# A change to a kernel

A Trainium2 kernel in raw Bass. Each change is traced through the code before it is run; then its result is given, and at the end why.

## The inputs

From the reference program:

~~~python
kernel_name = 'mk_seq_preln_d1_jaxref_r8_167e5a'
~~~

The reference program's inputs, by name, type and shape:

~~~text
L0_attn_x: float32 [2, 1024, 128]
L0_attn_Wq: float32 [128, 128]
L0_attn_bq: float32 [128]
L0_attn_Wk: float32 [128, 128]
L0_attn_bk: float32 [128]
L0_attn_Wv: float32 [128, 128]
L0_attn_bv: float32 [128]
L0_attn_Wo: float32 [128, 128]
L0_attn_bo: float32 [128]
L0_attn_rel_emb: float32 [32, 16]
L0_ffn_router_w: float32 [8, 128]
L0_ffn_router_b: float32 [8]
L0_ffn_w1: float32 [8, 128, 512]
L0_ffn_b1: float32 [8, 512]
L0_ffn_w2: float32 [8, 512, 128]
L0_ffn_b2: float32 [8, 128]
L0_ffn_gamma: float32 [128]
L0_ffn_beta: float32 [128]
~~~

## The kernel

This version passes the check below. Parts that the changes do not touch are left out, as marked.

~~~python
from contextlib import ExitStack
import numpy as np
import concourse.bass as bass
from concourse import mybir
F32 = mybir.dt.float32
BF16 = mybir.dt.bfloat16
FP16 = mybir.dt.float16
ALU = mybir.AluOpType
ACT = mybir.ActivationFunctionType
AX = mybir.AxisListType
B, N, D, H, HD = 2, 1024, 128, 16, 8
F = 512
NBUCKET, MAXDIST = 32, 128
SCALE = float(HD) ** -0.5
EPS = 1e-5
TILES = B * N // 128
TPB = N // 128
HG = 4
GPB = H // HG
G = B * GPB
NPART = 3
HP = HG // 2
KS = (NPART * 2 + 1) * HD
MROW = KS
KST = MROW + 2
IC = 512
# ... lines 27 to 33 left out
STEPS = [(ic, jb) for ic in range(N // IC) for jb in range(4 * (ic + 1))]
NSTEP = len(STEPS)
FIRST_STEP = {ic: STEPS.index((ic, 0)) for ic in range(N // IC)}
# ... lines 37 to 39 left out
def s_units():
    out = []
    for ib in range(TPB):
        if ib >= 2:
            w = (ib - 1) * 128
            pieces = [(0, min(w, 512), 0)] + ([(512, w - 512, 1)] if w > 512 else [])
            for j0, pw, piece in pieces:
                nh = min(HP, 512 // pw)
                for q0 in range(0, HP, nh):
                    for e in range(2):
                        out.append(("far", ib, [2 * q + e for q in range(q0, q0 + nh)], j0, pw, piece))
        for e in range(2):
            out.append(("near", ib, [2 * q + e for q in range(HP)]))
# ... lines 53 to 59 left out
NSM = 3
JOBS = list(range(NU))
SPLIT = {SPLIT0: 0, NU - 2: 1}
# ... lines 63 to 90 left out
def slot_of(times, at):
    return next((s, pos) for c, s, pos in times if c > at)
def slot_times():
    times, t = [], 0.0
    for s in range(NSTEP):
        ic, jb = STEPS[(s + 1) % NSTEP]
        half = step_cols(ic, jb)[1] + 200 + (420 if near_cols(ic, jb) else 0)
        for pos, cost in enumerate((half, half, 4.2 * step_cols(*STEPS[s])[1])):
# ... lines 99 to 101 left out
def places():
# ... lines 103 to 105 left out
    def put(at, own, k):
        slots.setdefault(slot_of(times, at), []).append((own, k))
    for k in JOBS[:-1]:
        at = t * (S_START + (S_END - S_START) * sum(costs[:k]) / sum(costs[:-1]))
        if at >= t:
            put(at - t, 0, k)
    for k in JOBS[:-1]:
        at = t * (S_START + (S_END - S_START) * sum(costs[:k]) / sum(costs[:-1]))
        if k == M1_BEFORE:
            put(at, 0, NU - 1)
        if at < t:
            put(at, 1, k)
# ... lines 118 to 126 stand in the diff
    slots = {}
    at = [(s, pos) for s in range(FIRST_STEP[1] - 1) for pos in range(3)]
    for k in JOBS:
        if OWN0 + 4 <= k < NU - 1:
            slots.setdefault(at[(k - OWN0 - 4) * len(at) // (NU - 5 - OWN0)], []).append((0, k))
    for k in JOBS:
        if k == M1_BEFORE:
            slots[at[-1]].append((0, NU - 1))
        if k < FIRST0:
            slots[at[-1]].append((1, k))
    at = [(s, pos) for s in range(FIRST_STEP[1] - 1, NSTEP) for pos in range(3)]
    for k in JOBS:
        if FIRST0 <= k < NEXT0:
            slots.setdefault(at[(k - FIRST0) * len(at) // (NEXT0 - FIRST0)], []).append((1, k))
# ... lines 141 to 165 left out
def build(nc, x, early, late, vectors, table, out):
    ctx = ExitStack()
    with ctx:
        def sb(name, shape, dt=F32):
            return ctx.enter_context(nc.sbuf_tensor(name, shape, dt))
        def sem(name):
            return ctx.enter_context(nc.semaphore(name))
# ... lines 173 to 175 left out
        QS = sb("QS", [128, B, 2, NPART, N], BF16)
        QA = sb("QA", [128, 2, 2, HP, IC], BF16)
        KA = sb("KA", [128, 2, 2, HP, IC], BF16)
        TT = sb("TT", [128, GPB, HG, NEARU], FP16)
        NBH = sb("NBH", [128, H, 256], BF16)
        VG = sb("VG", [128, TPB, G, HG, 2 * HD])
        PT = sb("PT", [128, 3, HG, IC])
        OT = sb("OT", [128, G, N])
        FM = sb("FM", [128, TPB, HG, 3])
        NM = sb("NM", [128, 2, 16])
        MC = sb("MC", [128, 2, 4, 2, 2, HP], BF16)
        mrow = sb("mrow", [8, 2, IC], BF16)
        junk = sb("junk", [128, NSM, HG, 256], BF16)
        eps = sb("eps", [128, 1])
# ... lines 190 to 192 left out
        warm = sb("warm", [128, 1])
# ... lines 194 to 199 left out
        late_s = sb("late_s", [128, D + 2 * F])
        wo_s, w1_s = late_s[:, 0:D], late_s[:, D:D + F]
        w2_s = late_s[:, D + F:D + 2 * F].rearrange("p (t d) -> p t d", d=D)
# ... lines 203 to 216 left out
        work = QS[:, :, :, :, :].rearrange("p b q a n -> p (b q a n)").bitcast(F32)
# ... lines 218 to 227 left out
        R = [PT[:, 1, :, :], OT[:, 4:6, :].rearrange("p g (c n) -> p (g c) n", n=IC)]
# ... lines 229 to 233 left out
        SM = ps[:, 4:4 + NSM, :]
        OV = ps[:, 7, :]
        qk_d = nc.dram_tensor("qk_scratch", (2, 2, 2 * G, NPART * HD, HP * IC), BF16, kind="Internal")
# ... lines 237 to 240 left out
        s_early = sem("s_early")
        s_rows = sem("s_rows")
        s_eps = sem("s_eps")
        s_zero = sem("s_zero")
        s_idle = sem("s_idle")
        s_cst = sem("s_cst")
        s_d0 = sem("s_d0")
        s_var = sem("s_var")
        s_sd = sem("s_sd")
        s_xn = sem("s_xn")
        s_tp = sem("s_tp")
        s_xt = sem("s_xt")
        s_q1 = sem("s_q1")
        s_q3 = [[sem(f"s_q3{b}{x}") for x in "qk"] for b in range(B)]
        s_mid = sem("s_mid")
        s_r = sem("s_r")
        s_p0 = sem("s_p0")
        s_p1 = sem("s_p1")
        s_vc = sem("s_vc")
        s_v = sem("s_v")
        s_f = sem("s_f")
        s_fst = [sem(f"s_fst{i}") for i in range(2)]
        s_rev = sem("s_rev")
        s_tl = sem("s_tl")
        s_nbd = sem("s_nbd")
        s_tt = sem("s_tt")
        s_flip = sem("s_flip")
        s_nbh = sem("s_nbh")
        s_qst = [[sem(f"s_qst{b}{c}") for c in range(2)] for b in range(B)]
        s_late = sem("s_late")
        s_xb = sem("s_xb")
        s_ldqk = [[sem(f"s_ldqk{p}{i}") for i in range(2)] for p in range(2)]
        s_ldk = [[sem(f"s_ldk{p}{i}") for i in range(2)] for p in range(2)]
        s_warm = sem("s_warm")
# ... lines 275 to 293 left out
        e_tb = sem("e_tb"); e_xb = sem("e_xb")
        e_z = sem("e_z")
        e_v3 = sem("e_v3"); e_r3 = sem("e_r3")
        e_sc = sem("e_sc")
        e_u = sem("e_u")
        s_p2 = sem("s_p2")
# ... lines 300 to 306 stand in the diff
        SIDE = 2 * G * TILE
        def load_q(eng, g, p, c):
            at = 2 * c * SIDE + 2 * g * TILE
            for e in range(2):
                for u in range(2):
                    r0 = 64 * e + 24 * u
                    eng.dma_start(QA[r0:r0 + 24, p, c, :, :].rearrange("r h n -> r (h n)"),
                                  bass.AP(qk_d, at + e * TILE, [[LINE, NPART * HD], [1, LINE]])
                                  ).then_inc(s_ldqk[p][c], 16)
            for e in range(2):
                eng.dma_start(QA[64 * e + 48:64 * e + KS, p, c, :, :].rearrange("r h n -> r (h n)"),
                              bass.AP(qk_d, at + e * TILE, [[NPART * LINE, HD], [1, LINE]])
                              ).then_inc(s_ldqk[p][c], 16)
        def load_k(eng, g, p, c, done=s_ldqk):
            at = (2 * c + 1) * SIDE + 2 * g * TILE
            for e in range(2):
                eng.dma_start(KA[64 * e:64 * e + 48, p, c, :, :].rearrange("r h n -> r (h n)"),
                              bass.AP(qk_d, at + e * TILE, [[LINE, 2 * HD], [0, NPART], [1, LINE]])
                              ).then_inc(done[p][c], 16)
            for e in range(2):
                eng.dma_start(KA[64 * e + 48:64 * e + KS, p, c, :, :].rearrange("r h n -> r (h n)"),
                              bass.AP(qk_d, at + e * TILE + 2 * HD * LINE, [[LINE, HD], [1, LINE]])
                              ).then_inc(done[p][c], 16)
        @block.sync
        def _(sp):
            xv = x.rearrange("b (t p) d -> p (b t) d", p=128)
            for k in range(2 * B):
                sp.dma_start(X[:, 4 * k:4 * k + 4, :], xv[:, 4 * k:4 * k + 4, :]).then_inc(s_x[k], 16)
            sp.dma_start(rows[:, :, :], bass.AP(vectors.tensor, 0, [[0, 128], [D, 5], [1, D]])).then_inc(s_rows, 16)
            def store(b, c, qk):
                sp.wait_ge(s_q3[b][qk], c + 1)
                at = (2 * c + qk) * SIDE + b * 2 * GPB * TILE
                if qk == 0:
                    for h in range(HP):
                        sp.dma_start(bass.AP(qk_d, at + h * IC, [[NPART * LINE, 64], [LINE, NPART], [1, IC]]),
# ... lines 342 to 352 stand in the diff
                    r0 = 64 * e + MROW
                    sp.dma_start(QA[r0:r0 + 2, p, half, :, :],
                                 mrow[4 * e:4 * e + 4, half, :]).then_inc(s_md[half], 16)
            def gather(g, c0, c1, done):
                b, hg = g // GPB, g % GPB
                num = NUM[:, b * TPB:(b + 1) * TPB, :].rearrange("p t d -> p (t d)")
                for h in range(HG):
                    r0 = 32 * hg + HD * h
                    sp.dma_start(DEN[r0:r0 + HD, b, c0:c1], OT[32 * h + HD:32 * h + 2 * HD, g, c0:c1]).then_inc(done, 16)
                for h in range(HG):
                    r0 = 32 * hg + HD * h
                    sp.dma_start(num[r0:r0 + HD, c0:c1], OT[32 * h:32 * h + HD, g, c0:c1]).then_inc(done, 16)
            sp.wait_ge(s_f, 1)
            sp.dma_start(bass.AP(fr_d, 0, [[H, 128], [128 * H, XC], [1, H]]), Fr[:, :, :]).then_inc(s_fst[0], 16)
            sp.wait_ge(s_f, 2)
# ... lines 368 to 391 stand in the diff
            def load(g, p, sums=()):
                if g:
                    second_half(g + 1, 1 - p)
                move_m(p, 1, g)
                for k in sums[:1]:
# ... lines 397 to 402 stand in the diff
            def second_half(g, p):
                sp.wait_ge(s_str, 2 * NSTEP * (g - 1))
                load_q(sp, g, p, 1)
            for r in range(0, G // 2 - 2):
                for p in range(2):
                    load(2 * r + p, p)
            load(G - 4, 0, sums=(0, 1))
            load(G - 3, 1, sums=(2, 3))
# ... lines 411 to 417 left out
            for c in range(2):
                sp.wait_ge(s_ov, 2 + 2 * (G - 1) + c + 1)
                gather(G - 1, c * IC, (c + 1) * IC, s_g[2 + c])
            ov = out.rearrange("b (t p) d -> p (b t) d", p=128)
            for c in range(4):
                sp.wait_ge(e_u, c + 1)
                sp.dma_start(ov[:, 4 * c:4 * c + 4, :],
                             U[:, c % 2, :].rearrange("p (t d) -> p t d", t=4)).then_inc(e_out[c % 2], 16)
            sp.wait_ge(e_out[0], 32)
            sp.wait_ge(e_out[1], 32)
        @block.gpsimd
        def _(pool):
            def ones(p):
                nc.gpsimd.memset(KA[:, p, :, :, :].rearrange("p c h n -> p (c h n)"), 1.0).then_inc(s_zero, 1)
            def add_bv(b):
                for half in range(2):
                    pool.wait_ge(s_vc, 2 * b + half + 1)
                    v = VG[:, 4 * half:4 * half + 4, b * GPB:(b + 1) * GPB, :, 0:HD].rearrange("p t g h d -> p t (g h) d")
                    bv = rows[:, 0, :].rearrange("p (o x d) -> p o x d", o=1, d=HD)
                    nc.gpsimd.tensor_tensor(v, v, bv.broadcast_to([128, 4, H, HD]), ALU.add).then_inc(s_v, 1)
            def second_batch_norm(k):
# ... lines 439 to 443 left out
                pool.wait_ge(s_p1, 2 * k - 2)
                for t in range(4 * k, 4 * k + 4):
                    last = nc.gpsimd.tensor_scalar(XN[:, t, :], X[:, t, :], mv[:, t, 0:1], rs[:, t:t + 1],
                                                   ALU.subtract, ALU.mult)
                last.then_inc(s_xn, 1)
# ... lines 449 to 467 stand in the diff
                pool.wait_ge(s_r, k + 1)
                nc.gpsimd.tensor_tensor(R[1][:, k, :], R[1][:, k, :], q[:, 0, :], ALU.subtract).then_inc(s_p0, 1)
                pool.wait_ge(s_p0, 2 * k + 1)
                nc.gpsimd.tensor_copy(q[:, 1, :], R[1][:, k, :]).then_inc(s_p0, 1)
                pool.wait_ge(s_p0, 2 * k + 2)
                nc.gpsimd.tensor_tensor(q[:, 2, :], R[1][:, k, :], q[:, 1, :], ALU.subtract).then_inc(s_q3[1][qk], 1)
            add_bv(1)
# ... lines 475 to 487 stand in the diff
            np2 = [1]
            def own(ins):
                np2[0] += 1
                ins.then_inc(s_p2, 1)
                pool.wait_ge(s_p2, np2[0])
            def rstd(c, dst, ready, done, n):
                pool.wait_ge(ready, n)
# ... lines 495 to 517 left out
        def _(act):
            act.dma_start(table_s[:, :], table).then_inc(s_tab, 16)
            act.dma_start(early_s[:, :], early).then_inc(s_early, 16)
            act.wait_ge(s_eps, 1)
            nc.scalar.activation(warm[:, :], eps[:, :], ACT.Sqrt).then_inc(s_warm, 1)
            def turned(b, half):
                act.wait_ge(s_tp, TASK["T", b, half] + 1)
                nc.scalar.copy(xnT[:, b, half * IC:(half + 1) * IC], ps[:, BANK["T", b, half], :]).then_inc(s_xt, 1)
            def first_parts(b, c):
                for qk in range(2):
                    act.wait_ge(s_tp, TASK["QK"[qk], b, c] + 1)
                    nc.scalar.activation(QS[:, b, qk, 0, c * IC:(c + 1) * IC], ps[:, BANK["QK"[qk], b, c], :],
                                         ACT.Identity, bias=cols[:, qk:qk + 1]).then_inc(s_q1, 1)
                    if b:
                        nc.scalar.activation(R[1][:, 2 * c + qk, :], ps[:, BANK["QK"[qk], b, c], :],
                                             ACT.Identity, bias=cols[:, qk:qk + 1]).then_inc(s_r, 1)
            def copy_v(b):
                for half in range(2):
                    act.wait_ge(s_tp, TASK["V", b, half] + 1)
                    nc.scalar.copy(VG[:, 4 * half:4 * half + 4, b * GPB:(b + 1) * GPB, :, 0:HD].rearrange("p t g h d -> p t (g h) d"),
                                   ps[:, BANK["V", b, half], :].rearrange("p (t x d) -> p t x d", t=4, d=HD)
                                   ).then_inc(s_vc, 1)
            def copy_nbh(i):
                act.wait_ge(s_flip, i + 1)
                nc.scalar.copy(NBH[:, :, 32 * i:32 * i + 32],
                               ps[:, FLIP_BANK[i], :].rearrange("p (c h) -> p h c", h=H)).then_inc(s_nbh, 1)
            def deviation(k):
                act.wait_ge(s_var, k + 1)
                nc.scalar.activation(sd[:, 4 * k:4 * k + 4], mv[:, 4 * k:4 * k + 4, 1], ACT.Sqrt,
                                     bias=eps[:, :]).then_inc(s_sd, 1)
            def copy_tt(hg):
                nc.scalar.copy(TT[:, hg, :, :], TL.rearrange("p (u h) -> p h u", h=H)[:, HG * hg:HG * hg + HG, :]).then_inc(s_tt, 1)
# ... lines 550 to 584 stand in the diff
                    act.wait_ge(s_str, 2 * NSTEP * g + 2 * s + q + 1)
                    if q == 0:
                        act.wait_ge(s_pv, NSTEP * g + s + 1)
                    nc.scalar.activation(PT[:, s % 3, 2 * q:2 * q + 2, off:off + w],
                                         ST[:, q, :, off:off + w], ACT.Exp).then_inc(s_exp, 1)
            def sums(g, ic):
# ... lines 591 to 598 stand in the diff
                        exps(g + 1, 0)
                    if s == FIRST_STEP[1] - 1:
                        sums(g, 0)
                    if last:
                        for n in tasks_at(s):
                            task(n)
                sums(g, 1)
# ... lines 606 to 610 left out
                    nc.scalar.copy(tT[:, c % 2, :], bank).then_inc(e_tTs, 1)
                elif kind[0] == "h":
                    f = int(kind[1])
                    act.wait_ge(e_pe["h"], h_count(n))
                    nc.scalar.activation(hidden(c, f), bank, ACT.Relu,
                                         bias=cols[:, 4 + f:5 + f]).then_inc(e_hs, 1)
# ... lines 617 to 623 stand in the diff
                task(n)
        @block.vector
        def _(dve):
            n0 = [0]
            def own(ins):
                n0[0] += 1
                ins.then_inc(s_d0, 1)
                dve.wait_ge(s_d0, n0[0])
            nc.vector.memset(eps[:, :], EPS).then_inc(s_eps, 1)
# ... lines 633 to 645 left out
            def norm(k):
                dve.wait_ge(s_sd, k + 1)
                own(nc.vector.reciprocal(rs[:, 4 * k:4 * k + 4], sd[:, 4 * k:4 * k + 4]))
                for t in range(4 * k, 4 * k + 4):
                    last = nc.vector.tensor_scalar(XN[:, t, :], X[:, t, :], mv[:, t, 0:1], rs[:, t:t + 1],
                                                   ALU.subtract, ALU.mult)
                last.then_inc(s_xn, 1)
            def split(c, qk):
                k = c * 2 + qk
                dve.wait_ge(s_q1, k + 1)
                bank = ps[:, BANK["QK"[qk], 0, c], :]
                q = QS[:, 0, qk, :, c * IC:(c + 1) * IC]
# ... lines 658 to 667 stand in the diff
                dve.wait_ge(s_tp, TASK["F", 0, 0] + 1)
                nc.vector.scalar_tensor_tensor(Fr[:, :, :], got[:, 1, :, :], SCALE, mask[1],
                                               ALU.mult, ALU.add).then_inc(s_f, 1)
                own(nc.vector.scalar_tensor_tensor(Ff[:, :, :], got[:, 0, :, :], SCALE / BSC, mask[0],
                                                   ALU.mult, ALU.add))
                own(nc.vector.tensor_copy(F16[:, 0, :, :], Ff[:, :, :]))
                own(nc.vector.tensor_tensor(Ff[:, :, :], Ff[:, :, :], F16[:, 0, :, :], ALU.subtract))
                nc.vector.tensor_scalar(F16[:, 1, :, :], Ff[:, :, :], LSC, None, ALU.mult).then_inc(s_f, 1)
            def copy_nbh(i):
                dve.wait_ge(s_flip, i + 1)
                nc.vector.tensor_copy(NBH[:, :, 32 * i:32 * i + 32],
                                      ps[:, FLIP_BANK[i], :].rearrange("p (c h) -> p h c", h=H)).then_inc(s_nbd, 1)
            stats0(0)
            norm(0)
# ... lines 682 to 697 stand in the diff
                dve.wait_ge(s_smr, n + 1)
                if u[0] == "m":
                    half = u[1]
                    nc.vector.tensor_copy(mrow[:, half, :], bank.bitcast(BF16)[0:8, 0:IC]).then_inc(s_smf, 1)
                    return
                ib, heads = u[1], u[2]
# ... lines 704 to 708 left out
                else:
                    w = 128 if ib == 0 else 256
                    nb = NBH[:, (g % GPB) * HG:(g % GPB + 1) * HG, :]
# ... lines 712 to 716 left out
                if k in SPLIT:
                    half = SPLIT[k]
                    dve.wait_ge(s_smf, n + NSM + 1)
                    fm = FM[:, 4 * half:4 * half + 4, :, :].rearrange("p i h q -> p (i h) q")
                    nm = NM[:, half, :]
                    m0, m1 = (MC[:, half, :, :, q, :] for q in range(2))
                    v = 4 * g + 2 * half
                    nc.vector.tensor_reduce(nm, fm, AX.X, ALU.max, negate=True).then_inc(s_dm, 1)
                    dve.wait_ge(s_dm, v + 1)
                    nm3 = nm.rearrange("p (i q e) -> p i e q", q=HP, e=2)
                    nc.vector.tensor_copy(m0, nm3).then_inc(s_dm, 1)
                    dve.wait_ge(s_dm, v + 2)
                    nc.vector.tensor_tensor(m1, nm3, m0, ALU.subtract).then_inc(s_ms, 1)
            def invert_first(i):
                if i == 0:
# ... lines 732 to 739 stand in the diff
                    invert_first(RECIP_AFTER.index(k))
            n2 = [0]
            def own2(ins):
                n2[0] += 1
                ins.then_inc(s_d2, 1)
                dve.wait_ge(s_d2, n2[0])
            def invert(c, part, parts):
                w = IC // parts
                if c >= 2:
                    dve.wait_ge(s_g[1], 128 * (GPB - 1))
# ... lines 750 to 772 left out
            def norm2(c):
                dve.wait_ge(e_r2, c + 1)
                for i in range(4):
                    t = 4 * c + i
                    last = nc.vector.tensor_scalar(T2[c][:, i * 128:(i + 1) * 128], X1[:, t, :], mv[:, t, 0:1],
                                                   sd[:, t:t + 1], ALU.subtract, ALU.mult)
# ... lines 779 to 789 left out
            def scaled(c):
# ... lines 791 to 793 left out
                for i in range(4):
                    z, u = (a[:, c % 2, i * 128:(i + 1) * 128] for a in (Z, U))
                    last = nc.vector.scalar_tensor_tensor(u, z, mv[:, 4 * c + i, 0:1], rows[:, 2, :],
                                                          ALU.subtract, ALU.mult)
                last.then_inc(e_sc, 1)
            def finish(c):
# ... lines 800 to 802 left out
                for i in range(4):
                    t, u = 4 * c + i, U[:, c % 2, i * 128:(i + 1) * 128]
                    last = nc.vector.scalar_tensor_tensor(u, u, rs[:, t:t + 1], X1[:, t, :], ALU.mult, ALU.add)
# ... lines 806 to 836 left out
        def _(pe):
# ... lines 838 to 843 left out
            def task_t(b, half):
                pe.wait_ge(s_xn, 2 * b + half + 1)
                for i in range(4):
                    last = nc.tensor.transpose(ps[:, BANK["T", b, half], i * 128:(i + 1) * 128],
                                               XN[:, b * TPB + 4 * half + i, :], idf[:, :])
                last.then_inc(s_tp, 1)
            def task_qk(b, c, qk):
                pe.wait_ge(s_xt, 2 * b + c + 1)
                nc.tensor.matmul(ps[:, BANK["QK"[qk], b, c], :], (wq_s, wk_s)[qk][:, :],
                                 xnT[:, b, c * IC:(c + 1) * IC], start=True, stop=True).then_inc(s_tp, 1)
            def task_v(b, half):
                for i in range(4):
                    j0 = (4 * half + i) * 128
                    last = nc.tensor.matmul(ps[:, BANK["V", b, half], i * 128:(i + 1) * 128],
                                            xnT[:, b, j0:j0 + 128], wv_s[:, :], start=True, stop=True)
                last.then_inc(s_tp, 1)
            def task_qks(b, c):
                for qk in range(2):
# ... lines 862 to 868 stand in the diff
                                 start=True, stop=True).then_inc(s_flip, 1)
            def keep_busy(bank, count):
                for _ in range(count):
                    nc.tensor.matmul(ps[:, bank, :], idle[:, 0:128], idle[:, :], start=True, stop=True)
            pe.wait_ge(s_idle, 1)
# ... lines 874 to 893 stand in the diff
                    bank, half = SM[:, n % NSM, :], u[1]
                    pe.wait_ge(s_smf, n + 1)
                    pe.wait_ge(s_ms, 2 * g + half + 1)
                    for i in range(4):
                        last = nc.tensor.transpose(bank.bitcast(BF16)[0:8, i * 128:(i + 1) * 128],
                                                   MC[:, half, i, :, :, :].rearrange("p e q h -> p (e q h)"), idb[:, :])
# ... lines 900 to 930 left out
            def biases(hg, s):
# ... lines 932 to 934 left out
                for q in range(2 if near else 0):
                    for h in range(2 * q, 2 * q + 2):
                        for c, u0, n in near:
                            for e in range(2):
                                r0 = 64 * c + 32 * e
                                last = nc.tensor.matmul(ST[r0:r0 + 32, q, h % 2, off:off + n], flb[:, 32 * e:32 * e + 32],
                                                        TT[:, hg, h, u0:u0 + n], start=False, stop=True,
                                                        skip_group_check=True)
                    last.then_inc(s_str, 1)
            def values(g, p, s):
# ... lines 945 to 949 left out
                for h in range(HG):
                    last = nc.tensor.matmul(OV[32 * h:32 * h + 2 * HD, off:off + w], VG[:, jb, g, h, :],
# ... lines 952 to 954 left out
            def task(n):
                kind, c = TASKS2[n]
                bank = ps[:, BANKS2[n], :]
                if n == 0:
                    pe.wait_ge(s_late, 16)
# ... lines 960 to 982 left out
                else:
                    def tile_of(i):
                        return ps[:, LAST_BANK + i, 0:128] if c == 3 else bank[:, i * 128:(i + 1) * 128]
                    if c == 3:
                        for ready, count in ((e_x1, 4), (e_z, 3), (e_tTs, 4)):
                            pe.wait_ge(ready, count)
                    order = ([(f, i) for f in range(4) for i in range(4)] if c == 3 else
                             [(f, i) for i in range(4) for f in range(4)])
                    for k, (f, i) in enumerate(order):
# ... lines 992 to 994 left out
                                                w2_s[:, f, :], start=(f == 0), stop=(f == 3), skip_group_check=True)
                last.then_inc(e_pe[kind[0]], 1)
            def group(g, p, load, last=False, first=False):
                def s_units_at(s, pos):
                    for later, k in (SLOTS0 if first else SLOTS).get((s, pos), []):
# ... lines 1000 to 1008 stand in the diff
                        at = (g, p, s + 1)
                    else:
                        at = None if last else (g + 1, 1 - p, 0)
                        if g + 1 < GPB:
                            pe.wait_ge(s_tt, g + 2)
                    if at:
                        scores(*at, 0)
                    s_units_at(s, 0)
                    if at:
                        scores(*at, 1)
                    s_units_at(s, 1)
                    if at:
                        biases(at[0] % GPB, at[2])
                    if s == 0 and g % GPB == 0:
                        pe.wait_ge(s_v, 2 + 2 * (g // GPB))
                        pe.wait_ge(s_zero, 3)
                    values(g, p, s)
                    s_units_at(s, 2)
                    if last:
# ... lines 1028 to 1048 stand in the diff
            nc.tensor.matmul(ps[0:64, 0, 0:64], flb[:, 0:64], flb[:, 0:64], start=True, stop=True).then_inc(s_pv, 3)
            keep_busy(1, 12)
            pe.wait_ge(s_tt, 1)
            for q in range(2):
                scores(0, 0, 0, q)
                job(0, 0, OWN0 + 2 * q)
                job(0, 0, OWN0 + 2 * q + 1)
            biases(0, 0)
            group(0, 0, 1, first=True)
            group(1, 1, 2)
            for r in range(1, G // 2 - 1):
                for p in range(2):
                    group(2 * r + p, p, r + 1 + p)
            group(G - 2, 0, G // 2)
            group(G - 1, 1, 0, last=True)
            for n in range(len(WITHIN), len(TASKS2)):
                if n == len(WITHIN):
                    pe.wait_ge(s_exp, 2 + 2 * NSTEP * G)
                task(n)
def h_count(n):
    return sum(k[0] == "h" for k, _ in TASKS2[:n + 1])
def stage0_tasks():
    order = [("F", 0, 0)]
# ... lines 1072 to 1086 stand in the diff
    large = exact + (np.log(np.maximum(n, 1).astype(np.float32) / np.float32(exact))
                     / np.float32(np.log(MAXDIST / exact)) * np.float32(NBUCKET - exact)).astype(np.int32)
    return np.where(n < exact, np.maximum(n, 0), np.minimum(large, NBUCKET - 1))
def _constants():
    n = np.arange(BW) - 127
# ... lines 1092 to 1108 left out
    return np.stack([oh, ohr], 1), np.stack([mask_hi, mask_rev]).reshape(2 * XC, 128).T, flip
def kernel(L0_attn_x, L0_attn_Wq, L0_attn_bq, L0_attn_Wk, L0_attn_bk, L0_attn_Wv, L0_attn_bv, L0_attn_Wo,
# ... lines 1111 to 1117 left out
    col = lambda v: _np.asarray(v).reshape(-1, D).T
    heads = _np.arange(D).reshape(GPB, HP, 2, HD)
    q_order, k_order = heads.transpose(1, 0, 2, 3).reshape(-1), heads.transpose(0, 2, 3, 1).reshape(-1)
    early = _np.concatenate([_np.asarray(L0_attn_Wq)[q_order].T, _np.asarray(L0_attn_Wk)[k_order].T, _np.asarray(L0_attn_Wv).T,
# ... lines 1122 to 1125 left out
    late = _np.concatenate([_np.asarray(L0_attn_Wo).T, _np.asarray(L0_ffn_w1)[0], w2], axis=1)
# ... lines 1127 to 1131 left out
    arrays = {"x": L0_attn_x, "early": early, "late": late, "vectors": vectors, "table": table}
# ... lines 1133 to 1142 left out
~~~

## The check

Each version is built for the chip and then run in the instruction-level simulator with its race detector on. The run must end, and the outputs must be finite and agree with the reference within bounds. A version can fail by a data race, a semaphore race, a deadlock, NaN or inf, wrong values, a read of memory that it has not written, or a refusal by the build. The simulator fills memory that was never written with NaN and refuses most reads of bytes that still belong to an earlier tile. The race detector takes semaphore waits and drains, with what follows from them, as order. Queue order serves between TensorE's matmuls and transposes, except in the row-tile case below; on another engine it does not order a compute instruction's write after an earlier compute instruction's read, whatever the distance. It also counts as data races, when nothing orders them, two engines on one PSUM bank and 32-partition quadrant, reads included; two matmuls from different row tiles of one tiling mode into one bank and quadrant; and two Pool instructions in which different Q7 cores both read or both write the same 16 partitions, the cores being counted from each operand's start partition. A wait on an engine's compute instruction covers its earlier compute instructions. Most reads of SBUF or PSUM bytes last written under another tensor's name are refused, padding included.

## Change 1, to the kernel above

~~~diff
--- before.py
+++ after.py
@@ -118,9 +118,9 @@
     return slots
 S_START, S_END = 0.04, 1.03
 SLOTS = places()
-T_AT = {2: 0, 4: 1}
-QK_AT = {6: ((0, 0), (0, 1)), 8: ((1, 0), (1, 1))}
-V_AT = {10: 0, 12: 1}
+T_AT = {2: 0, 8: 1}
+QK_AT = {4: 0, 10: 1}
+V_AT = {13: 0, 15: 1}
 RECIP_AFTER = (6, 14, 22, 30)
 OWN0 = 17
 def places0():
@@ -300,7 +300,6 @@
         e_out = [sem(f"e_out{i}") for i in range(2)]
         block = ctx.enter_context(nc.Block())
         LOADED_Q, LOADED_K = 16 * 6, 16 * 4
-        LOADED = LOADED_Q + LOADED_K
         STORED = 16 * (HP + NPART)
         LINE = HP * IC
         TILE = NPART * HD * LINE
@@ -342,11 +341,11 @@
                                      QS[64 * h:64 * h + 64, b, qk, :, c * IC:(c + 1) * IC]).then_inc(s_qst[b][c], 16)
                 else:
                     for a in range(NPART):
-                        sp.dma_start(bass.AP(qk_d, at + a * HD * LINE, [[TILE, 2 * GPB], [IC, HD * HP], [1, IC]]),
-                                     QS[:, b, qk, a, c * IC:(c + 1) * IC]).then_inc(s_qst[b][c], 16)
-            def load_half(g, p, c):
-                load_q(sp, g, p, c)
-                load_k(sp, g, p, c)
+                        store_keys(b, c, a)
+            def store_keys(b, c, a):
+                at = (2 * c + 1) * SIDE + b * 2 * GPB * TILE + a * HD * LINE
+                sp.dma_start(bass.AP(qk_d, at, [[TILE, 2 * GPB], [IC, HD * HP], [1, IC]]),
+                             QS[:, b, 1, a, c * IC:(c + 1) * IC]).then_inc(s_qst[b][c], 16)
             def move_m(p, half, g):
                 sp.wait_ge(s_smf, POS[g, NU - 1 if half else M0] + NSM + 1)
                 for e in range(2):
@@ -368,24 +367,29 @@
             for part in range(2):
                 sp.dma_start(bass.AP(f16_d, part * BW * H, [[H, 128], [128 * H, XC], [1, H]]),
                              F16[:, part, :, :]).then_inc(s_fst[1], 16)
+            def key_part(c, a):
+                ready, count = ((s_q1, 2 * c + 2), (s_mid, 2 * c + 2), (s_q3[0][1], c + 1))[a]
+                sp.wait_ge(ready, count)
+                store_keys(0, c, a)
+            key_part(0, 0)
+            key_part(0, 1)
             store(0, 0, 0)
-            store(0, 0, 1)
+            key_part(0, 2)
             sp.wait_ge(s_qst[0][0], STORED)
             load_q(sp, 0, 0, 0)
+            key_part(1, 0)
             store(0, 1, 0)
-            store(0, 1, 1)
+            key_part(1, 1)
+            key_part(1, 2)
             sp.wait_ge(s_qst[0][1], STORED)
             load_q(sp, 0, 0, 1)
+            load_q(sp, 1, 1, 0)
+            load_q(sp, 1, 1, 1)
             move_m(0, 0, 0)
-            sp.wait_ge(s_zero, 3)
-            load_half(1, 1, 0)
-            load_half(1, 1, 1)
+            sp.dma_start(late_s[:, :], late).then_inc(s_late, 16)
             for c in range(2):
                 for qk in range(2):
                     store(1, c, qk)
-            sp.dma_start(late_s[:, :], late).then_inc(s_late, 16)
-            for c in range(2):
-                sp.wait_ge(s_qst[1][c], STORED)
             def gather_all(g):
                 sp.wait_ge(s_ov, 2 + 2 * (g + 1))
                 gather(g, 0, N, s_g[g // GPB])
@@ -397,6 +401,9 @@
                     gather_all(k)
                 move_m(1 - p, 0, g + 1)
                 sp.wait_ge(s_str, 2 * NSTEP * g + 2 * (FIRST_STEP[1] + 4))
+                if g + 2 == GPB:
+                    for c in range(2):
+                        sp.wait_ge(s_qst[1][c], STORED)
                 load_q(sp, g + 2, p, 0)
                 for k in sums[1:]:
                     gather_all(k)
@@ -449,19 +456,23 @@
             ones(0)
             pool.wait_ge(s_zero, 1)
             nc.gpsimd.memset(mhalf[:, :], -0.5).then_inc(s_p2, 1)
-            for c in range(2):
-                pool.wait_ge(s_mid, 2 * c + 1)
-                q = QS[:, 0, 0, :, c * IC:(c + 1) * IC]
-                nc.gpsimd.tensor_tensor(q[:, 2, :], R[0][:, 2 * c, :], q[:, 1, :], ALU.subtract).then_inc(s_q3[0][0], 1)
+            ones(1)
+            pool.wait_ge(s_zero, 2)
+            nc.gpsimd.memset(VG[:, :, :, :, HD:2 * HD].rearrange("p t g h d -> p (t g h) d"), 1.0).then_inc(s_zero, 1)
+            pool.wait_ge(s_mid, 1)
+            q = QS[:, 0, 0, :, 0:IC]
+            nc.gpsimd.tensor_tensor(q[:, 2, :], R[0][:, 0, :], q[:, 1, :], ALU.subtract).then_inc(s_q3[0][0], 1)
+            pool.wait_ge(s_zero, 3)
+            pool.wait_ge(s_qst[0][0], STORED)
+            load_k(pool, 0, 0, 0, s_ldk)
             pool.wait_ge(s_p2, 1)
             second_batch_norm(2)
             second_batch_norm(3)
-            pool.wait_ge(s_xn, 4)
-            ones(1)
-            pool.wait_ge(s_zero, 2)
-            nc.gpsimd.memset(VG[:, :, :, :, HD:2 * HD].rearrange("p t g h d -> p (t g h) d"), 1.0).then_inc(s_zero, 1)
             pool.wait_ge(s_rows, 16)
             add_bv(0)
+            load_k(pool, 1, 1, 0, s_ldk)
+            pool.wait_ge(s_qst[0][1], STORED)
+            load_k(pool, 1, 1, 1, s_ldk)
             for k in range(4):
                 c, qk = k // 2, k % 2
                 q = QS[:, 1, qk, :, c * IC:(c + 1) * IC]
@@ -475,13 +486,14 @@
             pool.wait_ge(s_xn, 4)
             for t in range(TILES):
                 nc.gpsimd.tensor_tensor(X[:, t, :], X[:, t, :], rows[:, 1, :], ALU.add).then_inc(s_xb, 1)
-            for c in range(2):
-                pool.wait_ge(s_qst[1][c], STORED)
             for g in range(G - 1):
                 p = g % 2
                 if g:
                     pool.wait_ge(s_str, 2 * NSTEP * g)
                     load_k(pool, g + 1, 1 - p, 1, s_ldk)
+                if g + 2 == GPB:
+                    for c in range(2):
+                        pool.wait_ge(s_qst[1][c], STORED)
                 if g + 2 < G:
                     pool.wait_ge(s_str, 2 * NSTEP * g + 2 * (FIRST_STEP[1] + 4))
                     load_k(pool, g + 2, p, 0, s_ldk)
@@ -550,35 +562,31 @@
             deviation(0)
             turned(0, 0)
             deviation(1)
+            act.wait_ge(s_early, 16)
+            first_parts(0, 0)
             act.wait_ge(s_fst[0], 16)
             act.dma_start(rev[:, :], bass.AP(fr_d, 0, [[H, 128], [1, 256 * H]])).then_inc(s_rev, 16)
-            act.wait_ge(s_early, 16)
-            first_parts(0, 0)
-            turned(0, 1)
-            first_parts(0, 1)
-            copy_v(0)
-            act.wait_ge(s_zero, 1)
-            act.wait_ge(s_qst[0][0], STORED)
-            load_k(act, 0, 0, 0)
-            for i in range(0, 8, 2):
-                copy_nbh(i)
-            act.wait_ge(s_qst[0][1], STORED)
-            load_k(act, 0, 0, 1)
             act.wait_ge(s_fst[1], 32)
             for part in range(2):
                 act.dma_start(TL[64 * part:64 * part + 64, :],
                               bass.AP(f16_d, part * BW * H, [[H, 64], [1, NEARU * H]])).then_inc(s_tl, 16)
+            act.wait_ge(s_warm, 1)
+            nc.scalar.activation(warm[:, :], eps[:, :], ACT.Exp).then_inc(s_warm, 1)
+            turned(0, 1)
+            first_parts(0, 1)
+            for i in NBH_ACT:
+                copy_nbh(i)
+            copy_v(0)
             turned(1, 0)
+            act.wait_ge(s_zero, 1)
+            act.wait_ge(s_qst[0][1], STORED)
+            load_k(act, 0, 0, 1)
+            first_parts(1, 0)
             turned(1, 1)
-            first_parts(1, 0)
             act.wait_ge(s_tl, 32)
             copy_tt(0)
             first_parts(1, 1)
             copy_v(1)
-            for hg in range(1, GPB):
-                copy_tt(hg)
-            act.wait_ge(s_warm, 1)
-            nc.scalar.activation(warm[:, :], eps[:, :], ACT.Exp).then_inc(s_warm, 1)
             def exps(g, s):
                 off, w = step_cols(*STEPS[s])
                 for q in range(2):
@@ -591,8 +599,11 @@
                 act.wait_ge(s_pv, NSTEP * g + 3 + (NSTEP if ic else FIRST_STEP[1]))
                 nc.scalar.copy(OT[:, bass.ds(g, 1), ic * IC:(ic + 1) * IC].rearrange("p o n -> p (o n)"),
                                OV[:, :]).then_inc(s_ov, 1)
-            def group(g, last=False):
+            def group(g, last=False, first=False):
                 for s in range(NSTEP):
+                    if first and s == FIRST_STEP[1] - 1:
+                        for hg in range(1, GPB):
+                            copy_tt(hg)
                     if s + 1 < NSTEP:
                         exps(g, s + 1)
                     elif not last:
@@ -617,7 +628,7 @@
             exps(0, 0)
             for r in range(0, G // 2 - 1):
                 for p in range(2):
-                    group(2 * r + p)
+                    group(2 * r + p, first=r + p == 0)
             group(G - 2)
             group(G - 1, last=True)
             for n in range(len(WITHIN), len(TASKS2)):
@@ -658,10 +669,10 @@
                 R_ = R[0][:, k, :]
                 own(nc.vector.scalar_tensor_tensor(R_, bank, cols[:, qk:qk + 1], q[:, 0, :],
                                                    ALU.add, ALU.subtract))
-                mid = nc.vector.tensor_copy(q[:, 1, :], R_).then_inc(s_mid, 1)
-                if qk:
+                nc.vector.tensor_copy(q[:, 1, :], R_).then_inc(s_mid, 1)
+                if k:
                     dve.wait_ge(s_mid, k + 1)
-                    nc.vector.tensor_tensor(q[:, 2, :], R_, q[:, 1, :], ALU.subtract).then_inc(s_q3[0][1], 1)
+                    nc.vector.tensor_tensor(q[:, 2, :], R_, q[:, 1, :], ALU.subtract).then_inc(s_q3[0][qk], 1)
             def bias_table():
                 got = ps[:, BANK["F", 0, 0], 0:2 * XC * H].rearrange("p (a c h) -> p a c h", a=2, c=XC)
                 mask = [mk_s[:, a, :, :].broadcast_to([128, XC, H]) for a in range(2)]
@@ -682,16 +693,17 @@
             dve.wait_ge(s_early, 16)
             bias_table()
             stats0(1)
-            norm(1)
             nc.vector.tensor_copy(idb[:, :], idf[:, :]).then_inc(s_cst, 1)
             nc.vector.tensor_copy(flb[:, :], flp[:, :]).then_inc(s_cst, 1)
-            for c in range(2):
-                for qk in range(2):
-                    split(c, qk)
-            for i in range(1, 8, 2):
-                copy_nbh(i)
+            for qk in range(2):
+                split(0, qk)
+            norm(1)
             for k in range(2, 4):
                 stats0(k)
+            for i in NBH_DVE:
+                copy_nbh(i)
+            for qk in range(2):
+                split(1, qk)
             def unit(g, p, k):
                 u, n = UNITS[k], POS[g, k]
                 bank = SM[:, n % NSM, :]
@@ -732,8 +744,8 @@
                     dve.wait_ge(s_g[0], 128 * GPB)
                 den = DEN[:, 0, 128 * i:128 * i + 128]
                 nc.vector.reciprocal(den, den).then_inc(s_rc, 1)
-            dve.wait_ge(s_nbh, 4)
-            dve.wait_ge(s_nbd, 4)
+            dve.wait_ge(s_nbh, len(NBH_ACT))
+            dve.wait_ge(s_nbd, len(NBH_DVE))
             for g, k in STREAM:
                 unit(g, g % 2, k)
                 if g == G - 1 and k in RECIP_AFTER:
@@ -862,7 +874,7 @@
                     task_qk(b, c, qk)
             def task_flip(i):
                 if FLIP_BANK[i] < 2:
-                    pe.wait_ge(s_vc, 2)
+                    pe.wait_ge(s_xt, FLIP_BANK[i] + 1)
                 if i >= 4:
                     pe.wait_ge(s_nbd if i % 2 else s_nbh, (i - 4) // 2 + 1)
                 nc.tensor.matmul(ps[:, FLIP_BANK[i], :], flb[:, 64:192], rev[:, 512 * i:512 * i + 512],
@@ -874,20 +886,28 @@
             keep_busy(5, 5)
             pe.wait_ge(s_tab, 16)
             task_f()
-            keep_busy(5, 7)
+            keep_busy(5, 2)
             pe.wait_ge(s_early, 16)
             task_t(0, 0)
             task_qks(0, 0)
             task_t(0, 1)
             task_qks(0, 1)
-            task_v(0, 0)
-            task_v(0, 1)
             pe.wait_ge(s_f, 2)
             pe.wait_ge(s_ov, 2)
             pe.wait_ge(s_cst, 2)
             pe.wait_ge(s_rev, 16)
-            for i in range(8):
+            for i in range(4):
                 task_flip(i)
+            pe.wait_ge(s_mid, 2)
+            task_v(0, 0)
+            task_v(0, 1)
+            for i in range(4, 8):
+                task_flip(i)
+            def operands(p, half, n):
+                by_act = (p, half) == (0, 1)
+                pe.wait_ge(s_ldqk[p][half], LOADED_Q * n + (LOADED_K if by_act else 0))
+                if n > 1 or not by_act:
+                    pe.wait_ge(s_ldk[p][half], LOADED_K * (n - by_act))
             def job(g, p, k):
                 u, n = UNITS[k], POS[g, k]
                 if u[0] == "m":
@@ -1000,9 +1020,7 @@
                         if later and last:
                             continue
                         if later and k in HALF_UNITS:
-                            pe.wait_ge(s_ldqk[1 - p][HALF_UNITS[k]], LOADED + LOADED_Q * (load - 1))
-                            if load > 1:
-                                pe.wait_ge(s_ldk[1 - p][HALF_UNITS[k]], LOADED_K * (load - 1))
+                            operands(1 - p, HALF_UNITS[k], load)
                         job(g + later, 1 - p if later else p, k)
                 for s in range(NSTEP):
                     if s + 1 < NSTEP:
@@ -1028,21 +1046,21 @@
                         for n in tasks_at(s):
                             task(n)
             HALF_UNITS = {0: 0, min(k for k, u in enumerate(UNITS) if u[0] != "m" and u[1] >= 4): 1}
-            pe.wait_ge(s_q3[0][1], 2)
-            pe.wait_ge(s_nbh, 4)
-            pe.wait_ge(s_nbd, 4)
-            keep_busy(4, 6)
+            pe.wait_ge(s_mid, 4)
+            pe.wait_ge(s_nbh, len(NBH_ACT))
+            pe.wait_ge(s_nbd, len(NBH_DVE))
             for k in JOBS[:JOBS.index(OWN0)]:
                 if k in T_AT:
                     task_t(1, T_AT[k])
-                for c, qk in QK_AT.get(k, ()):
-                    task_qk(1, c, qk)
+                if k in QK_AT:
+                    pe.wait_ge(s_vc, 2)
+                    task_qks(1, QK_AT[k])
                 if k in V_AT:
                     if k == min(V_AT):
                         pe.wait_ge(s_r, 2)
                     task_v(1, V_AT[k])
                 if k in HALF_UNITS:
-                    pe.wait_ge(s_ldqk[0][HALF_UNITS[k]], LOADED)
+                    operands(0, HALF_UNITS[k], 1)
                 job(0, 0, k)
             pe.wait_ge(s_r, 4)
             pe.wait_ge(s_vc, 4)
@@ -1072,15 +1090,18 @@
     for half in range(2):
         order += [("T", 0, half), ("Q", 0, half), ("K", 0, half)]
     order += [("V", 0, 0), ("V", 0, 1)]
-    order += [("T", 1, 0), ("T", 1, 1), ("Q", 1, 0), ("K", 1, 0), ("Q", 1, 1), ("K", 1, 1), ("V", 1, 0), ("V", 1, 1)]
+    for half in range(2):
+        order += [("T", 1, half), ("Q", 1, half), ("K", 1, half)]
+    order += [("V", 1, 0), ("V", 1, 1)]
     bank = {("F", 0, 0): 6}
     bank.update({("T", 0, 0): 0, ("T", 0, 1): 1, ("Q", 0, 0): 2, ("K", 0, 0): 3, ("Q", 0, 1): 4,
-                 ("K", 0, 1): 5, ("V", 0, 0): 0, ("V", 0, 1): 1,
-                 ("T", 1, 0): 2, ("T", 1, 1): 3, ("Q", 1, 0): 0, ("K", 1, 0): 1, ("Q", 1, 1): 2,
-                 ("K", 1, 1): 3, ("V", 1, 0): 0, ("V", 1, 1): 1})
+                 ("K", 0, 1): 5, ("V", 0, 0): 2, ("V", 0, 1): 3,
+                 ("T", 1, 0): 0, ("T", 1, 1): 1, ("Q", 1, 0): 2, ("K", 1, 0): 3, ("Q", 1, 1): 0,
+                 ("K", 1, 1): 1, ("V", 1, 0): 2, ("V", 1, 1): 3})
     return {t: n for n, t in enumerate(order)}, bank
 TASK, BANK = stage0_tasks()
 FLIP_BANK = [6, 7, 0, 1, 6, 7, 0, 1]
+NBH_ACT, NBH_DVE = (0, 2, 4, 5, 6, 7), (1, 3)
 def _bucket(n):
     n = np.asarray(n)
     exact = NBUCKET // 2
~~~

### Trace

1. Hunks in order.
- `T_AT`/`QK_AT`/`V_AT`: batch 1 tasks at jobs 2, 4, 8, 10, 13, 15.
- `LOADED` goes, `store_keys` splits the key store, and `load_half` goes.
- SP: `key_part` waits on `s_q1`, `s_mid`, `s_q3[0][1]`. Q loads of g=1 move up, and the `s_qst[1]` waits move to `g + 2 == GPB`.
- Pool: both `ones` and the VG memset move up. Only the c=0 query third part stays. Three `load_k` calls go to `s_ldk`.
- ACT: reordered, six flip copies, late `copy_tt(1..3)`.
- DVE: `if k:` makes third parts for k=1,2,3 and increments `s_q3[0][qk]`. The order changes and two flip copies remain.
- PE: flips split around `task_v`, new waits, `operands`.
- Task order and banks: V(0) in 2,3; T(1) in 0,1; Q/K(1,0) in 2,3; Q/K(1,1) in 0,1; V(1) in 2,3.

2. Does the task numbering match the issue order? F=0, T00=1, Q=2, K=3, T01=4, Q=5, K=6, V=7,8, T10=9, QK=10,11, T11=12, QK=13,14, V=15,16. PE issues T at job 2, QK at 4, T at 8, QK at 10, V at 13 and 15, all below `OWN0 = 17`. The sequences are equal.

3. PSUM banks. V(0) overwrites banks 2,3 after `pe.wait_ge(s_mid, 2)`. Each `s_mid` follows an `own` of the bank read, and that read waited on `s_q1`, so both readers have finished. Flips 2,3 in banks 0,1 wait `s_xt` 1 and 2, the reads of T(0,·). Flip 4 (bank 6) waits `s_nbh` 1 = copy 0; flip 5 (bank 7) waits `s_nbd` 1 = copy 1; flip 6 waits `s_nbh` 2 = copy 2; flip 7 waits `s_nbd` 2 = copy 3. T(1,0) and T(1,1) in banks 0,1 come after `s_nbh` 6. Q/K(1,0) wait `s_vc` 2. Q/K(1,1) wait `s_xt` 4 for T's reads. V(1) waits `s_r` 2, covering both ACT reads of banks 2 and 3. SM banks 4,5 need DVE's reads for k=2,3, and `pe.wait_ge(s_mid, 4)` supplies them. No bank is left open.

4. Load counts. Buffer 0, half 0, n=1: `s_ldqk` 96 from SP, `s_ldk` 64 from Pool. Half 1: 96 by SP plus 64 by ACT = 160, no `s_ldk` wait. For n=2: half 0 wants 192 and 128; half 1 wants 256 and 64, matching Pool's g=1 `load_k(2, 0, 1)`. Buffer 1, n=1: 96 and 64 in both halves, from `load_k(pool, 1, 1, ·)`. For n=2: 192 and 128. The counts agree with the issued transfers.

5. Are KA writes ordered after the memsets? Pool waits `s_zero` 3 before its first load, and ACT waits `s_zero` 1, which covers KA buffer 0, its only target. `STORED` is 16*5: two query transfers and three key ones, still five.

6. Is there a wait cycle in the preamble? DVE `split(0,·)` needs ACT `first_parts(0, 0)`, which needs PE's Q/K(0,0), which needs `s_xt` 1. `norm(1)` then feeds T(0,1). ACT's `s_fst[1]` needs only `s_f` 2 from `bias_table`. PE's `s_mid` 2 needs `split(0,·)`, and ACT copies 4 to 7 need the later flips. ACT's `s_qst[0][1]` needs `split(1,·)`, which needs flip copies 1 and 3 and `s_q1` 4, both produced before ACT reaches that wait. No cycle appears.

7. `s_xn`: DVE gives 1 and 2, Pool 3 and 4. The Pool norms need statistics of k=2,3, which DVE now issues after `norm(1)`. The waiting lines of `second_batch_norm` are left out, so this rests on unchanged code.

8. `s_q3[0][0]` now has two producers. Pool: `pool.wait_ge(s_mid, 1)`, then `tensor_tensor(q[:, 2, :], ...)` on columns 0:IC with `.then_inc(s_q3[0][0], 1)`. DVE at k=2: `nc.vector.tensor_tensor(q[:, 2, :], ...)` on columns IC:2*IC with `.then_inc(s_q3[0][qk], 1)`, qk=0. The consumer `store(0, 0, 0)` does `sp.wait_ge(s_q3[b][qk], c + 1)`, that is value 1, then reads all three parts of QS, columns 0:IC. Must Pool's increment come first?

9. What DVE needs before k=2: `split(0,·)`, `norm(1)`, `stats0(2)`, `stats0(3)`, flip copies 1 and 3, `s_q1` 3. `s_q1` 3 comes from ACT `first_parts(0, 1)`, behind `turned(0, 1)`, `s_fst[0]`, `s_fst[1]` and `s_warm`. The `s_fst` transfers are issued by SP before any `key_part`. PE's waits for flips 0 to 3 are `s_f`, `s_ov` 2, `s_cst`, `s_rev`, `s_xt`. No printed wait here depends on Pool's third-part operation: Pool's `s_zero` and `s_xn` 3 are not waited on by these engines before DVE's k=2. ACT's `s_zero` 1 comes later and is an earlier Pool instruction anyway. Lines 633 to 645, with `stats0`, are left out; the printed part gives no such dependency.

10. Pool meanwhile runs `ones(0)`, `mhalf`, `ones(1)` and the VG memset before its third part. The architecture page of the Trainium skill says the engines have independent streams and synchronize only through semaphores. So DVE's k=2 increment can raise `s_q3[0][0]` to 1 first, and SP would store columns 0:IC while Pool has not written part 2. The before version had both increments on Pool, in order. Even if Pool usually wins, value 1 can be met by either increment.

11. Do the other waits share this? `s_q3[0][0]` >= 2 needs both, so `store(0, 1, 0)` is sound. `s_q3[0][1]`, `s_mid` and `s_q1` each have one producer engine. `s_nbh` and `s_nbd` are each single-engine. `s_ldqk[0][1]`, fed by SP and ACT, is waited at the full total of 160.

12. PT slot 1 as R[0]: exps at step 1 overwrite it. DVE's last read (k=3) is covered through later DVE `s_smf` increments that PE jobs need, and Pool's read through `s_qst[0][1]` and the loads. `copy_tt(1..3)` at s=3 precedes PE's `s_tt` 2 wait at the end of group 0; where TL lies is left out.

13. Weighing: banks, counts and progress hold in the printed lines. The open fault is the wait for `s_q3[0][0]` at 1, which unordered increments of Pool and DVE can satisfy. It should be reported as a semaphore race; a data race on QS part 2 is its consequence and the second candidate. The forecast is a failure by semaphore race.

Verdict before the run: it fails with a semaphore race (chance of passing: 14 in 100).

### Result

The version failed with a semaphore race.

~~~text
SemaphoreRace: DVE (I-1270) increments semaphore 118:s_q30q from 1 to 2 and is not ordered after SP (I-67)'s wait for it >= 1, which can be met by Pool (I-355) (incremented it to 1) and also by this update: on hardware the wait may pass after either.
~~~

## Trying a fix

Steps 8 to 10 found this fault. `118:s_q30q` is `s_q3[0][0]`: SP (I-67) is the wait for 1 in `store(0, 0, 0)`, Pool (I-355) the c=0 third part, raising it to 1, and DVE (I-1270) the increment at k=2, to 2. DVE's must follow Pool's.

~~~diff
--- before.py
+++ after.py
@@ -673,4 +673,6 @@
                 if k:
                     dve.wait_ge(s_mid, k + 1)
+                    if k == 2:
+                        dve.wait_ge(s_q3[0][0], 1)
                     nc.vector.tensor_tensor(q[:, 2, :], R_, q[:, 1, :], ALU.subtract).then_inc(s_q3[0][qk], 1)
             def bias_table():
~~~

At k=2 DVE now waits for the count of 1, which only Pool's increment can supply, so its own increment follows the one that SP's wait counted. Pool's third part needs `s_mid` 1, given by DVE at k=0, and Pool's own memsets, so no cycle appears in the printed lines. The totals stay 1 and 2. The remaining risk is a second fault that this one hid, in the reordered preamble or in left-out lines. Chance of passing: 82 in 100.

The patched version passed the check.

The pass confirms that the added wait removes the reported race and closes no wait cycle; it was not run on a chip. It cures the fault: Pool's increment now precedes DVE's. "DVE's must follow Pool's" is too strong: following SP's wait would also be safe, as would a semaphore of Pool's own. The patch gives up DVE's freedom to run its k=2 third part, and what follows it, before Pool's.

## Why change 1 failed

An increment that a wait did not count, and that could meet it in place of one it counted, is safe only if it is ordered after that wait or after the increments that the wait counted. The message applies this rule. The Trainium skill's architecture overview adds that engines synchronize only through semaphores. Before the change both increments came from Pool's `for c in range(2)` loop, in order.

A chip could be harmed too: if DVE came first, SP could store part 2 before Pool wrote it. Wrong output on a chip: not run.

The trace in hindsight. The forecast was right, and steps 8 to 10 decided it. The recount agrees: 96, 64, 160 and 256 for the loads, 5 transfers for `STORED`, task numbers 0 to 16. Steps 7, 9 and 12 touched left-out lines (`stats0`, `second_batch_norm`, the place of `TL`); the message confirms the missing order of step 9, and the pass of the patched version supports steps 3 to 7, 11 and 12 for the simulator only. The data race on `QS` in step 13 would be a consequence of the same fault; the patched version does not have it.

To carry over. When part of a loop's work moves to another engine but keeps its semaphore, check each wait below the full total: any producer ordered neither after that wait nor after the increments it counts can meet it in place of the one whose data is read.
